# A change to a kernel

A Trainium2 kernel in raw Bass for eight cores. Each change is traced through the code before it is run; then its result is given, and at the end why.

## The inputs

From the reference program:

~~~python
kernel_name = 'mk_sandwich_d1_jaxref_4096_957ae6'
~~~

The reference program's inputs, by name, type and shape, before any split over the cores:

~~~text
L0_attn_u: float32 [4, 4096, 4096]
L0_attn_Lambda_ri: float32 [64, 2]
L0_attn_p_ri: float32 [64, 2]
L0_attn_q_ri: float32 [64, 2]
L0_attn_Vc_ri: float32 [64, 64, 2]
L0_attn_Ct_ri: float32 [1, 64, 2]
L0_attn_Bp: float32 [64, 1]
L0_attn_D: float32 [1]
L0_attn_log_step: float32 [1]
L0_ffn_gate_qweight: int32 [512, 11008]
L0_ffn_gate_scales: float32 [32, 11008]
L0_ffn_gate_qzeros: int32 [32, 1376]
L0_ffn_gate_g_idx: int32 [4096]
L0_ffn_up_qweight: int32 [512, 11008]
L0_ffn_up_scales: float32 [32, 11008]
L0_ffn_up_qzeros: int32 [32, 1376]
L0_ffn_up_g_idx: int32 [4096]
L0_ffn_down_qweight: int32 [1376, 4096]
L0_ffn_down_scales: float32 [86, 4096]
L0_ffn_down_qzeros: int32 [86, 512]
L0_ffn_down_g_idx: int32 [11008]
~~~

## The kernel

This version passes the check below. Parts that the changes do not touch are left out, as marked.

~~~python
import numpy as np
import ml_dtypes
import concourse.bass as bass
import concourse.mybir as mybir
from concourse.bass_utils import run_bass_kernel_spmd
F32 = mybir.dt.float32
BF16 = mybir.dt.bfloat16
U16 = mybir.dt.uint16
AF = mybir.ActivationFunctionType
ALU = mybir.AluOpType
P = 128
D = 4096
TOK = 2048
NT = TOK // P
INTER = 11008
NCH = INTER // P
EPS = 1e-5
NPL = 4
NG = 8
NBANK = 5
GB = [5, 6, 3, 4]
UB = [0, 1, 2, 7]
XSB = 7
NGRP = 22
RING = 4
NMG = 8
NKB = 11
TGW = 16384
UNITS = [(mg, kb) for mg in range(NMG) for kb in range(NKB)]
REM = [(0, 0), (2, 0), (0, 1), (2, 1), (1, 0), (1, 1)]
def inter_order():
    out = []
    for c in range(NCH):
        p = np.arange(P)
        if c < 80:
            kb, r = divmod(c, 8)
            s, h = divmod(r, 2)
            out.append(1024 * kb + 8 * p + 4 * h + s)
        else:
            third, nib = REM[c - 80]
            out.append(10240 + 2 * (128 * third + p) + nib)
    return np.concatenate(out)
def build_program():
    nc = bass.Bass("TRN2", target_bir_lowering=False)
    def dram_in(name, shape, dt):
        return nc.dram_tensor(name, list(shape), dt, kind="ExternalInput")
    x_h = dram_in("x", [TOK, D], F32)
# ... lines 48 to 64 left out
    out_h = nc.dram_tensor("out", [TOK, D], F32, kind="ExternalOutput")
    x1_h = nc.dram_tensor("x1_scr", [TOK, D], F32, kind="Internal")
    kpad_h = nc.dram_tensor("kpad_scr", [4224], BF16, kind="Internal")
    zc_h = {m: nc.dram_tensor("zc_" + m, [NCH, D], U16, kind="Internal") for m in "gu"}
    zcd_h = nc.dram_tensor("zc_d", [NCH, D], U16, kind="Internal")
    hs_h = nc.dram_tensor("h_scr", [4, P, NCH, 512], BF16, kind="Internal")
    wd_h = nc.dram_tensor("wd_scr", [NMG, P, NCH, 512], BF16, kind="Internal")
    base = (nc.sbuf_base + 31) // 32 * 32
    top = nc.sbuf_top
    def sba(name, shape, dt, at):
        nbytes = int(np.prod(shape[1:])) * mybir.dt.size(dt)
        assert at % 32 == 0 and base + at + nbytes <= top, (name, at, nbytes)
        return nc.alloc_sbuf_tensor_at(name, list(shape), dt, offset=base + at)
    def run(start, end):
        cur = [start]
        def place(name, shape, dt):
            at = (cur[0] + 31) // 32 * 32
            cur[0] = at + int(np.prod(shape[1:])) * mybir.dt.size(dt)
            assert cur[0] <= end, (name, cur[0], end)
            return sba(name, shape, dt, at)
        return place
    XT = 3936
    R0 = XT + 131072
    keep = run(0, XT)
    ident = keep("ident", [P, P], BF16)
# ... lines 90 to 99 left out
    xt = sba("xt", [P, 65536], BF16, XT)
    xps = xt[:].ap[0][0]
    def xt_ap(col, dims):
        return bass.AP(xt[:].tensor, xt[:].offset + col, [[xps, P]] + dims)
    def ubf(c):
        return xt[:, 3 * TGW + c * 512 + 256:3 * TGW + c * 512 + 384]
    def uT(c):
        return xt[:, 3 * TGW + c * 512 + 384:3 * TGW + c * 512 + 512]
    pa = run(XT, XT + 32768)
    tan = pa("tan_s", [P, 2048], F32)
    dd = pa("dd", [P, 2048], F32)
# ... lines 111 to 143 left out
    toep = sba("toep", [P, D], BF16, R0)
    xb = [sba(f"xb{i}", [P, D], F32, R0 + 8192 + 16384 * i) for i in range(3)]
# ... lines 146 to 171 left out
    pbank = [nc.psum_tensor(f"pb{i}", [P, 512], F32).__enter__() for i in range(8)]
    def pbf(i):
        return pbank[i][:].bitcast(BF16)
    def colap(t, off, dims, rows=P):
        a = t[:]
        return bass.AP(a.tensor, a.offset + off, [[a.ap[0][0], rows]] + dims)
    def twice(t, n):
        return colap(t, 0, [[0, 2], [1, n]])
    sems = {}
    for nm in ["d_par", "d_tn0", "d_tn1", "d_tn2", "d_tn3", "d_tab", "d_id", "d_z", "d_zst", "d_kp", "d_t0", "d_t1", "d_t2", "d_t3",
               "d_x00", "d_x01", "d_x10", "d_x11", "d_x20", "d_x21",
               "d_x1s0", "d_x1s1",
               "d_g0", "d_g1", "d_u0", "d_u1", "d_wl", "d_h85", "d_wst", "d_hst",
               "d_hl0", "d_hl1", "d_hl2", "d_hl3",
               "d_r0", "d_r1", "d_r2", "d_r3", "d_xw0", "d_xw1", "d_xe0", "d_xe1",
               "p_a", "p_u", "p_conv", "p_xs", "p_g", "p_up", "p_d",
               "v_seq", "v_a", "v_dd", "v_vec", "v_rec", "v_z", "v_s1", "v_y", "v_s2", "v_x1", "v_s3",
               "v_wg", "v_wu", "v_wd", "v_h", "v_s4", "v_f",
               "a_seq", "a_a", "a_s1", "a_un", "a_uT", "a_r2", "a_nbx", "a_x1n", "a_xt",
               "a_silu", "a_ev", "a_f"]:
        sems[nm] = nc.alloc_semaphore(name=nm)
    for q in range(NGRP):
        sems[f"d_h{q}"] = nc.alloc_semaphore(name=f"d_h{q}")
    for tt in range(4):
        for q in range(4):
            sems[f"d_o{tt}_{q}"] = nc.alloc_semaphore(name=f"d_o{tt}_{q}")
    S = type("S", (), sems)
    d_x = [[S.d_x00, S.d_x01], [S.d_x10, S.d_x11], [S.d_x20, S.d_x21]]
    d_tn = [S.d_tn0, S.d_tn1, S.d_tn2, S.d_tn3]
    d_t = [S.d_t0, S.d_t1, S.d_t2, S.d_t3]
    d_x1s = [S.d_x1s0, S.d_x1s1]
    d_w = {"g": [S.d_g0, S.d_g1], "u": [S.d_u0, S.d_u1]}
    d_hl = [S.d_hl0, S.d_hl1, S.d_hl2, S.d_hl3]
    d_r = [S.d_r0, S.d_r1, S.d_r2, S.d_r3]
# ... lines 206 to 212 left out
    def W(eng, tag, sem, val):
        if val <= 0 or seen.get((tag, sem.name), 0) >= val:
            return
        seen[(tag, sem.name)] = val
        eng.wait_ge(sem, val)
    def n_g(t, g):
        return NG * t + NG - g
    def tg_outer(m, i):
        return (m == "g" and i == 0) or (m == "u" and i == NCH - 1)
    def n_plane(m, i, s):
        if s == NPL - 1:
            return 7 * i + 7
        return 7 * i + (4 + s if tg_outer(m, i) else 1 + s)
    def n_bank(m, i, tg):
        if tg_outer(m, i) and tg < 3:
            return 7 * i + tg + 1
        return 7 * i + 4 + tg
    def n_wgrp(M, q):
        return 25 * M + (25 if q == NGRP - 1 else q + 1)
    def n_obank(M, tt):
        return 25 * M + 22 + tt
    def extra(i):
        return 1 <= i <= 6
    def units_by(i):
        return min(len(UNITS), i + 1 + min(i, 6))
    blk = nc.Block().__enter__()
    @blk.sync
    def _(sy):
        sy.dma_start(out=ssm[:], in_=sp_h.ap()).then_inc(S.d_par, 16)
        sy.dma_start(out=vct[:], in_=vct_h.ap()).then_inc(S.d_par, 16)
        sy.dma_start(out=bp[:], in_=bp_h.ap()).then_inc(S.d_par, 16)
        for p in range(4):
            sy.dma_start(out=tan[0:64, 512 * p:512 * p + 512],
                         in_=bass.AP(tan_h, 512 * p, [[0, 64], [1, 512]])
                         ).then_inc(d_tn[p], 16)
        sy.dma_start(out=tab128[:], in_=tab128_h.ap()).then_inc(S.d_tab, 16)
        sy.dma_start(out=tab32[:], in_=tab32_h.ap()).then_inc(S.d_tab, 16)
        sy.dma_start(out=ident[:], in_=idb_h.ap()).then_inc(S.d_id, 16)
        sy.dma_start(out=bass.AP(kpad_h, 0, [[P, 1], [1, P]]),
                     in_=zero_h.ap()).then_inc(S.d_kp, 16)
        def load_x(t):
            for h in range(2):
                sy.dma_start(out=xb[t % 3][:, 2048 * h:2048 * h + 2048],
                             in_=bass.AP(x_h, t * P * D + 2048 * h, [[D, P], [1, 2048]])
                             ).then_inc(d_x[t % 3][h], 16)
        load_x(0)
        for m in "gu":
            sy.dma_start(out=zs[m][:], in_=zq_h[m].ap()).then_inc(S.d_z, 16)
        sy.dma_start(out=zsd[:], in_=zqd_h.ap()).then_inc(S.d_z, 16)
        load_x(1)
        sy.wait_ge(S.v_a, 5)
        sy.dma_start(out=bass.AP(kpad_h, P, [[P, 32], [1, P]]),
                     in_=ktb[:]).then_inc(S.d_kp, 16)
        sy.wait_ge(S.d_kp, 32)
        for k in range(4):
            sy.dma_start(out=toep[:, 1024 * k:1024 * k + 1024],
                         in_=bass.AP(kpad_h, 1 + 1024 * k, [[1, P], [1, 1024]])
                         ).then_inc(d_t[k], 16)
        load_x(2)
        def store_x1(t, h):
            sy.wait_ge(S.v_x1, 4 * t + 2 * h + 2)
            sy.dma_start(out=bass.AP(x1_h, t * P * D + 2048 * h, [[D, P], [1, 2048]]),
                         in_=xb[t % 3][:, 2048 * h:2048 * h + 2048]
                         ).then_inc(d_x1s[h], 16)
        def load_w(m, i):
            W(sy, "sy", v_w[m], NPL * (i - 1))
            ds = d_w[m][i % 2]
            sy.dma_start(out=qw[m][i % 2][:],
                         in_=bass.AP(qw_h[m], i * P * 1024, [[1024, P], [1, 1024]])
                         ).then_inc(ds, 16)
            sy.dma_start(out=sc[m][i % 2][:],
                         in_=bass.AP(sc_h[m], i * D, [[512, 8], [0, 16], [1, 512]])
                         ).then_inc(ds, 16)
            sy.dma_start(out=zz[m][i % 2][:],
                         in_=bass.AP(zc_h[m], i * D, [[512, 8], [0, 16], [1, 512]])
                         ).then_inc(ds, 16)
        sy.wait_ge(S.v_z, 3)
        for m in "gu":
            sy.dma_start(out=bass.AP(zc_h[m], 0, [[32, P], [D, NCH], [1, 32]]),
                         in_=zu[m][:]).then_inc(S.d_zst, 16)
        sy.dma_start(out=bass.AP(zcd_h, 0, [[2752, P], [1, 2752]]),
                     in_=zud[:]).then_inc(S.d_zst, 16)
        for m_ in range(NT):
            store_x1(m_, 0)
            store_x1(m_, 1)
            if m_ + 3 < NT:
                for h in range(2):
                    sy.wait_ge(d_x1s[h], 16 * (m_ + 1))
                sy.wait_ge(S.a_x1n, 4 * m_ + 4)
                load_x(m_ + 3)
            if m_ == NT - 3:
                sy.wait_ge(S.d_zst, 48)
                for h in range(2):
                    sy.wait_ge(d_x1s[h], 16 * (m_ + 1))
                sy.wait_ge(S.a_x1n, 4 * m_ + 4)
                load_w("g", 0)
            if m_ == NT - 2:
                for h in range(2):
                    sy.wait_ge(d_x1s[h], 16 * (m_ + 1))
                sy.wait_ge(S.a_x1n, 4 * m_ + 4)
                load_w("u", 0)
        for h in range(2):
            sy.wait_ge(d_x1s[h], 16 * NT)
        sy.wait_ge(S.a_x1n, 4 * NT)
        def load_unit(u):
            mg, kb = UNITS[u]
            sy.dma_start(out=qd[:], in_=bass.AP(qd_h, (mg * NKB + kb) * P * 1024,
                                                [[1024, P], [1, 1024]])
                         ).then_inc(S.d_wl, 16)
            if kb < 10:
                at = 8 * kb * D + 512 * mg
                sy.dma_start(out=sd[:, 0:512],
                             in_=bass.AP(sd_h, at, [[D, 8], [0, 16], [1, 512]])
                             ).then_inc(S.d_wl, 16)
                sy.dma_start(out=zd[:, 0:512],
                             in_=bass.AP(zcd_h, at, [[D, 8], [0, 16], [1, 512]])
                             ).then_inc(S.d_wl, 16)
                return
            for k, third in enumerate((0, 2, 1)):
                at = (80 + 2 * third) * D + 512 * mg
                sy.dma_start(out=sd[:, 512 * k:512 * k + 512],
                             in_=bass.AP(sd_h, at, [[D, 2], [0, 64], [1, 512]])
                             ).then_inc(S.d_wl, 16)
                sy.dma_start(out=zd[:, 512 * k:512 * k + 512],
                             in_=bass.AP(zcd_h, at, [[D, 2], [0, 64], [1, 512]])
                             ).then_inc(S.d_wl, 16)
        def store_unit(u):
            mg, kb = UNITS[u]
            n = 8 if kb < 10 else 6
            sy.wait_ge(S.v_wd, NPL * (u + 1))
            sy.dma_start(out=bass.AP(wd_h, mg * P * NCH * 512 + 8 * kb * 512,
                                     [[NCH * 512, P], [1, 512 * n]]),
                         in_=wdo[:, 0:512 * n]).then_inc(S.d_wst, 16)
        def store_h(i):
            sy.wait_ge(S.v_h, 4 * i + 4)
            sy.dma_start(out=bass.AP(hs_h, 512 * i, [[NCH * 512, P], [P * NCH * 512, 4], [1, 512]]),
                         in_=hT[:].rearrange("p (a b) -> p a b", a=4)).then_inc(S.d_hst, 16)
        def load_ring(n):
            M, q = divmod(n, NGRP)
            if n >= RING:
                W(sy, "sy", S.p_d, n_wgrp((n - RING) // NGRP, (n - RING) % NGRP))
            wide = min(4, NCH - 4 * q) * 512
            sy.dma_start(out=ring[n % RING][:, 0:wide],
                         in_=bass.AP(wd_h, (M % NMG) * P * NCH * 512 + q * 2048,
                                     [[NCH * 512, P], [1, wide]])
                         ).then_inc(d_r[n % RING], 16)
        def load_h(b, q):
            wide = min(4, NCH - 4 * q) * 512
            sy.dma_start(out=hb[:, q * 2048:q * 2048 + wide],
                         in_=bass.AP(hs_h, b * P * NCH * 512 + q * 2048,
                                     [[NCH * 512, P], [1, wide]])
                         ).then_inc(d_h[q], 16)
# ... lines 365 to 386 left out
        sy.dma_start(out=hb[:, 512 * (NCH - 2):512 * (NCH - 1)],
                     in_=bass.AP(hs_h, 512 * (NCH - 2), [[NCH * 512, P], [1, 512]])
                     ).then_inc(d_h[NGRP - 1], 16)
        for tg in range(4):
# ... lines 391 to 407 left out
                    nh += 1
    @blk.gpsimd
    def _(g):
        for h in range(2):
            g.wait_ge(d_x1s[h], 16 * NT)
        g.wait_ge(S.p_up, 7 * NCH)
        g.wait_ge(S.v_h, 4 * NCH)
        g.wait_ge(S.d_wst, 16 * len(UNITS))
        def load_xrow(j, q):
            g.dma_start(out=xrow[j % 2][:, 1024 * q:1024 * q + 1024],
                        in_=bass.AP(x1_h, j * P * D + 1024 * q, [[D, P], [1, 1024]])
                        ).then_inc(d_xw[j % 2], 16)
        def store_out(j, q):
            g.wait_ge(S.v_f, 2 * j + q // 2 + 1)
            g.dma_start(out=bass.AP(out_h, j * P * D + 1024 * q, [[D, P], [1, 1024]]),
                        in_=orow[j % 4][:, 1024 * q:1024 * q + 1024]
                        ).then_inc(d_o[j % 4][q], 16)
        for tt in range(2):
            for q in range(4):
                g.wait_ge(S.p_d, n_wgrp(1, 8 * tt + 2 * q + 1))
                load_xrow(tt, q)
        for b in range(3):
            for tt in range(2):
                g.wait_ge(S.v_f, 2 * (4 * b + tt) + 2)
                for q in range(4):
                    g.wait_ge(S.p_d, n_wgrp(NMG * (b + 1), 8 * tt + 2 * q + 1))
                    load_xrow(4 * b + tt + 2, q)
                    if q == 3:
                        store_out(4 * b + tt, 0)
            for q in range(4):
                for tt in range(2 if q == 0 else 0, 4):
                    if q > 0:
                        g.wait_ge(S.p_d, n_wgrp(NMG * (b + 1) + q, 3 + 4 * tt))
                    store_out(4 * b + tt, q)
            for tt in range(2):
                for q in range(4):
                    g.wait_ge(S.p_d, n_wgrp(NMG * (b + 1) + 4, 8 * tt + 2 * q + 1))
                    load_xrow(4 * b + 4 + tt, q)
        for k in range(2):
            for q in range(4):
                g.wait_ge(S.p_d, n_wgrp(4 * NMG - 1, 3 + 4 * k + q))
                g.dma_start(out=xlast[k][:, 1024 * q:1024 * q + 1024],
                            in_=bass.AP(x1_h, (14 + k) * P * D + 1024 * q, [[D, P], [1, 1024]])
                            ).then_inc(d_xe[k], 16)
        for tt in range(4):
            for q in range(4):
                store_out(12 + tt, q)
        for tt in range(4):
            for q in range(4):
                g.wait_ge(d_o[tt][q], 64)
    @blk.scalar
    def _(sc_):
        seq = 0
        for p in range(4):
            sc_.dma_start(out=tan[64:128, 512 * p:512 * p + 512],
                          in_=bass.AP(tan_h, 2048 + 512 * p, [[0, 64], [1, 512]])
                          ).then_inc(d_tn[p], 16)
        sc_.wait_ge(S.d_par, 48)
        sc_.activation(out=step[:], in_=ssm[:, 10:11], func=AF.Exp).then_inc(S.a_a, 1)
        for p in range(4):
            sc_.wait_ge(S.v_dd, p + 1)
            sc_.activation(out=den[:, 512 * p:512 * p + 512], in_=dd[:, 512 * p:512 * p + 512],
                           func=AF.Square).then_inc(S.a_a, 1)
        def norm_u(t):
            nonlocal seq
            sc_.wait_ge(S.v_s1, t + 1)
            sc_.activation(out=r1[:, t:t + 1], in_=mv1[:, 2 * t + 1:2 * t + 2], func=AF.Ln,
                           bias=eps_t[:, 0:1]).then_inc(S.a_seq, 1)
            seq += 1
            sc_.wait_ge(S.a_seq, seq)
            sc_.activation(out=r1[:, t:t + 1], in_=r1[:, t:t + 1], func=AF.Exp,
                           scale=-0.5).then_inc(S.a_seq, 1)
            seq += 1
            sc_.wait_ge(S.a_seq, seq)
            sc_.mul(b1[:, t:t + 1], nm1[:, t:t + 1], r1[:, t:t + 1]).then_inc(S.a_seq, 1)
            seq += 1
            sc_.mul(s1[:, t:t + 1], ssm[:, 11:12], r1[:, t:t + 1]).then_inc(S.a_s1, 1)
            sc_.wait_ge(S.a_seq, seq)
            W(sc_, "a", S.p_u, NG * t)
            for h in (1, 0):
                sc_.activation(out=xt_ap(3 * TGW + 383 + 8192 * h, [[512, 16], [-1, 128]]),
                               in_=xb[t % 3][:, 2048 * h:2048 * h + 2048].rearrange(
                                   "p (a b) -> p a b", a=16),
                               func=AF.Identity, scale=r1[:, t:t + 1],
                               bias=b1[:, t:t + 1]).then_inc(S.a_un, 1)
        def copy_u(t, g):
            W(sc_, "a", S.p_u, n_g(t, g))
            if t > 0:
                W(sc_, "a", S.p_conv, n_g(t - 1, g))
            sc_.activation(out=xt_ap(3 * TGW + 4 * g * 512 + 384, [[512, 4], [1, 128]]),
                           in_=pbf(5 + g % 2)[:, 0:512].rearrange("p (a b) -> p a b", a=4),
                           func=AF.Identity).then_inc(S.a_uT, 1)
        def copy_x(t, s):
            sc_.wait_ge(S.p_xs, 4 * t + s + 1)
            W(sc_, "a", S.d_zst, 48)
            if t == NT - 2:
                W(sc_, "a", S.p_u, NG * NT)
            if t == NT - 1:
                W(sc_, "a", S.p_conv, NG * NT)
            sc_.activation(out=xt_ap((t // 4) * TGW + s * 512 + (t % 4) * 128,
                                     [[2048, 8], [1, 128]]),
                           in_=pbf(XSB).rearrange("p (a b) -> p a b", a=8),
                           func=AF.Identity).then_inc(S.a_xt, 1)
        def scale_y(t):
            nonlocal seq
            sc_.wait_ge(S.v_s2, t + 1)
            sc_.activation(out=r2[:, t:t + 1], in_=mv2[:, 2 * t + 1:2 * t + 2], func=AF.Ln,
                           bias=eps_t[:, 0:1]).then_inc(S.a_seq, 1)
            seq += 1
            sc_.wait_ge(S.a_seq, seq)
            sc_.activation(out=r2[:, t:t + 1], in_=r2[:, t:t + 1], func=AF.Exp,
                           scale=-0.5).then_inc(S.a_r2, 1)
            sc_.wait_ge(S.a_r2, t + 1)
            sc_.mul(nbx[:, t:t + 1], nm2[:, t:t + 1], r2[:, t:t + 1]).then_inc(S.a_nbx, 1)
        def norm_x1(t):
            nonlocal seq
            sc_.wait_ge(S.v_s3, t + 1)
            sc_.activation(out=r3[:, t:t + 1], in_=mv3[:, 2 * t + 1:2 * t + 2], func=AF.Ln,
                           bias=eps_t[:, 0:1]).then_inc(S.a_seq, 1)
            seq += 1
            sc_.wait_ge(S.a_seq, seq)
            sc_.activation(out=r3[:, t:t + 1], in_=r3[:, t:t + 1], func=AF.Exp,
                           scale=-0.5).then_inc(S.a_seq, 1)
            seq += 1
            sc_.wait_ge(S.a_seq, seq)
            sc_.mul(b3[:, t:t + 1], nm3[:, t:t + 1], r3[:, t:t + 1]).then_inc(S.a_seq, 1)
            seq += 1
            sc_.wait_ge(S.a_seq, seq)
        def part_x1(t, q):
            W(sc_, "a", S.p_xs, 4 * t + q - 1)
            sc_.activation(out=x1n[q % 2][:], in_=xb[t % 3][:, 1024 * q:1024 * q + 1024],
                           func=AF.Identity, scale=r3[:, t:t + 1],
                           bias=b3[:, t:t + 1]).then_inc(S.a_x1n, 1)
        norm_u(0)
        for g in range(NG - 1, -1, -1):
            copy_u(0, g)
        for t in range(NT + 1):
            if t >= 1:
                scale_y(t - 1)
            if t + 1 < NT:
                norm_u(t + 1)
            more = t + 1 < NT
            if more:
                copy_u(t + 1, 7)
                copy_u(t + 1, 6)
            if t >= 1:
                norm_x1(t - 1)
                part_x1(t - 1, 0)
                part_x1(t - 1, 1)
            if more:
                copy_u(t + 1, 5)
                copy_u(t + 1, 4)
            if t >= 1:
                copy_x(t - 1, 0)
                part_x1(t - 1, 2)
            if more:
                copy_u(t + 1, 3)
            if t >= 1:
                copy_x(t - 1, 1)
                part_x1(t - 1, 3)
            if more:
                copy_u(t + 1, 2)
            if t >= 1:
                copy_x(t - 1, 2)
            if more:
                copy_u(t + 1, 1)
            if t >= 1:
                copy_x(t - 1, 3)
            if more:
                copy_u(t + 1, 0)
        for i in range(NCH):
            for tg in range(4):
                sc_.wait_ge(S.p_g, n_bank("g", i, tg))
                W(sc_, "a", S.v_h, 4 * (i - 1) + tg + 1)
                sc_.activation(out=silu[tg][:], in_=pbank[GB[tg]][:],
                               func=AF.Silu).then_inc(S.a_silu, 1)
        for b in range(4):
            for mg in range(NMG):
                M = b * NMG + mg
                banks = GB if M % 2 == 0 else UB
                for tt in range(4):
                    sc_.wait_ge(S.p_d, n_obank(M, tt))
                    if M == 0:
                        W(sc_, "a", S.p_up, 7 * NCH)
# ... lines 592 to 595 left out
                    sc_.activation(out=orow[tt][:, 512 * mg:512 * mg + 512],
                                   in_=pbank[banks[tt]][:],
                                   func=AF.Identity).then_inc(S.a_ev, 1)
            for tt in range(4):
                j = 4 * b + tt
                sc_.wait_ge(S.v_s4, j + 1)
                sc_.activation(out=r4[:, j:j + 1], in_=mv4[:, 2 * j + 1:2 * j + 2], func=AF.Ln,
                               bias=eps_t[:, 0:1]).then_inc(S.a_seq, 1)
                seq += 1
                sc_.wait_ge(S.a_seq, seq)
                sc_.activation(out=r4[:, j:j + 1], in_=r4[:, j:j + 1], func=AF.Exp,
                               scale=-0.5).then_inc(S.a_seq, 1)
                seq += 1
                sc_.wait_ge(S.a_seq, seq)
                W(sc_, "a", S.a_nbx, j + 1)
                sc_.activation(out=c4[:, j:j + 1], in_=nm4[:, j:j + 1], func=AF.Identity,
                               scale=r4[:, j:j + 1], bias=nbx[:, j:j + 1]).then_inc(S.a_seq, 1)
                seq += 1
                sc_.wait_ge(S.a_seq, seq)
                for h in range(2):
                    half = orow[tt][:, 2048 * h:2048 * h + 2048]
# ... lines 617 to 619 left out
    def _(v):
        seq = 0
        def self_tick(inst):
            nonlocal seq
            inst.then_inc(S.v_seq, 1)
            seq += 1
        self_tick(v.memset(eps_t[:], EPS))
        self_tick(v.memset(vr2[:], 0.0))
        self_tick(v.memset(vd2[:], 0.0))
        v.wait_ge(S.a_a, 1)
        self_tick(v.tensor_scalar(out=sig[:], in0=step[:], scalar1=0.5, scalar2=None, op0=ALU.mult))
        self_tick(v.tensor_scalar(out=nsig[:], in0=step[:], scalar1=-0.5, scalar2=None, op0=ALU.mult))
# ... lines 632 to 649 left out
        def p22(i):
            return colap(pr4[i], 0, [[2, 2], [1, 2]])
# ... lines 652 to 670 left out
        def stats_x(t):
            for h in range(2):
                v.wait_ge(d_x[t % 3][h], 16 * (t // 3 + 1))
                for k in range(4 * h, 4 * h + 4):
                    self_tick(v.bn_stats(out=st1[t % 2][:, 6 * k:6 * k + 6],
                                         in_=xb[t % 3][:, 512 * k:512 * k + 512]))
            v.wait_ge(S.v_seq, seq)
            self_tick(v.bn_aggr(out=mv1[:, 2 * t:2 * t + 2], in_=st1[t % 2][:]))
            v.wait_ge(S.v_seq, seq)
            v.tensor_scalar(out=nm1[:, t:t + 1], in0=mv1[:, 2 * t:2 * t + 1], scalar1=-1.0,
                            scalar2=None, op0=ALU.mult).then_inc(S.v_s1, 1)
# ... lines 682 to 694 left out
        def kc(k):
            return colap(kk, k, [[8, 32]])
# ... lines 697 to 766 left out
        def stats_y(t):
            v.wait_ge(S.v_seq, seq)
            self_tick(v.bn_aggr(out=mv2[:, 2 * t:2 * t + 2], in_=st2[t % 2][:]))
            v.wait_ge(S.v_seq, seq)
            v.tensor_scalar(out=nm2[:, t:t + 1], in0=mv2[:, 2 * t:2 * t + 1], scalar1=-1.0,
                            scalar2=None, op0=ALU.mult).then_inc(S.v_s2, 1)
# ... lines 773 to 789 left out
        def take_y(t):
            v.wait_ge(S.a_s1, t + 1)
            for g in range(NG - 1, -1, -1):
                n = n_g(t, g)
                cut = yb[:, 512 * g:512 * g + 512]
                v.wait_ge(S.p_conv, n)
                v.scalar_tensor_tensor(out=cut, in0=xb[t % 3][:, 512 * g:512 * g + 512],
                                       scalar=s1[:, t:t + 1],
                                       in1=pbank[(n - 1) % NBANK][:],
                                       op0=ALU.mult, op1=ALU.add).then_inc(S.v_y, 1)
                v.wait_ge(S.v_y, n)
                self_tick(v.bn_stats(out=st2[t % 2][:, 6 * g:6 * g + 6], in_=cut))
        def pair(t, at=0):
            return t[:, at:at + 1024].rearrange("p (a b) -> p a b", a=2)
        def unpack(out, src, s):
            self_tick(v.tensor_scalar(out=out, in0=src, scalar1=4 * s, scalar2=15,
                                      op0=ALU.logical_shift_right, op1=ALU.bitwise_and))
# ... lines 807 to 865 left out
        def make_h(i):
            if i > 0:
                v.wait_ge(S.d_hst, 16 * i)
            for tg in range(4):
                v.wait_ge(S.a_silu, 4 * i + tg + 1)
                v.wait_ge(S.p_up, n_bank("u", i, tg))
                v.tensor_tensor(out=hT[:, 512 * tg:512 * tg + 512], in0=silu[tg][:],
                                in1=pbank[UB[tg]][:], op=ALU.mult).then_inc(S.v_h, 1)
# ... lines 874 to 897 left out
        for b in range(4):
            for mg in range(NMG):
                M = b * NMG + mg
# ... lines 901 to 926 left out
    def _(te):
        te.wait_ge(S.d_par, 48)
        te.matmul(pbank[1][:, 0:1], vct[:, 0:P], bp[:], start=True, stop=True)
        te.matmul(pbank[1][:, 1:2], vct[:, P:2 * P], bp[:], start=True,
                  stop=True).then_inc(S.p_a, 1)
        te.wait_ge(S.v_vec, 2)
        for p in range(4):
            te.wait_ge(S.v_rec, p + 1)
            for l0 in range(4 * p, 4 * p + 4):
                o = pbank[0][:, 16 * l0:16 * l0 + 16]
                te.matmul(o, rr[:, P * l0:P * l0 + P], vr2[:], start=True, stop=False)
                inst = te.matmul(o, dr[:, P * l0:P * l0 + P], vd2[:], start=False, stop=True)
        inst.then_inc(S.p_a, 1)
        te.wait_ge(S.d_tab, 32)
        te.wait_ge(S.v_a, 3)
        te.matmul(pbank[2][0:32, 0:256], aa[0][:], tab128[:, 32:288], start=True, stop=False)
        te.matmul(pbank[2][0:32, 0:256], aa[1][:], tab128[:, 288:544], start=False,
                  stop=True).then_inc(S.p_a, 1)
        te.wait_ge(S.v_a, 4)
        for k, gk in enumerate((0, 1, 2, 2)):
            inst = te.matmul(pbank[3][0:32, 0:P], tab32[:, 32 * gk:32 * gk + 32],
                             m12[:, P * k:P * k + P], start=(k == 0), stop=(k == 3))
        inst.then_inc(S.p_a, 1)
        te.wait_ge(S.d_id, 16)
        def turn_u(t, g):
            W(te, "p", S.a_un, 2 * t + (1 if g >= 4 else 2))
            W(te, "p", S.a_uT, n_g(t, g) - 2)
            for k in range(4):
                inst = te.transpose(pbf(5 + g % 2)[:, P * k:P * k + P], ubf(4 * g + k), ident[:])
            inst.then_inc(S.p_u, 1)
        def turn_x(t, s):
            W(te, "p", S.a_x1n, 4 * t + s + 1)
            W(te, "p", S.a_xt, 4 * t + s)
            for k in range(8):
                at = 4 * (k % 2) + k // 2
                inst = te.transpose(pbf(XSB)[:, P * k:P * k + P],
                                    x1n[s % 2][:, at:at + 1017:8], ident[:])
            inst.then_inc(S.p_xs, 1)
        def conv(t, g):
            n = n_g(t, g)
            bank = pbank[(n - 1) % NBANK]
            W(te, "p", S.v_y, n - NBANK)
            for c in range(4 * g - 1, -1, -1):
                W(te, "p", S.a_uT, n_g(t, c // 4))
                for k in range((4 * g - c + 3) // 8 + 1):
                    W(te, "p", d_t[k], 16)
                te.matmul(bank[:], uT(c), toep[:, P * (4 * g - c):P * (4 * g - c) + 512],
                          start=(c == 4 * g - 1), stop=False)
            for k in range(4):
                W(te, "p", S.a_uT, n_g(t, g))
                inst = te.matmul(bank[:, P * k:512], uT(4 * g + k), toep[:, 0:512 - P * k],
                                 start=(g == 0 and k == 0), stop=(k == 3))
            inst.then_inc(S.p_conv, 1)
        for g in range(NG - 1, -1, -1):
            turn_u(0, g)
        for t in range(NT):
            more = t + 1 < NT
            conv(t, 7)
            conv(t, 6)
            if more:
                turn_u(t + 1, 7)
            conv(t, 5)
            if more:
                turn_u(t + 1, 6)
            conv(t, 4)
            if more:
                turn_u(t + 1, 5)
            for g in (3, 2, 1, 0):
                conv(t, g)
                if more and g > 0:
                    turn_u(t + 1, g + 1)
                if t >= 1 and g > 0:
                    turn_x(t - 1, 3 - g)
            if more:
                turn_u(t + 1, 1)
            if t >= 1:
                turn_x(t - 1, 3)
            if more:
                turn_u(t + 1, 0)
        def mm(m, i, s, c, tg):
            bank = pbank[(GB if m == "g" else UB)[tg]]
            return te.matmul(bank[:], wt[m][:, P * c:P * c + P],
                             xt[:, TGW * tg + 512 * c:TGW * tg + 512 * c + 512],
                             start=(c == 0), stop=(c == 31))
        def product(m, i):
            free, gone = (S.a_silu, 4 * (i - 1)) if m == "g" else (S.v_h, 4 * (i - 1))
            for c in range(32):
                W(te, "p", v_w[m], NPL * i + c // 8 + 1)
                for tg in range(4):
                    if c == 0 and i > 0:
                        W(te, "p", free, gone + tg + 1)
                    inst = mm(m, i, c // 8, c, tg)
                    if c == 31 or (c % 8 == 7 and tg == 3):
                        inst.then_inc(p_c[m], 1)
        def product_by_bank(m, i, tg):
            if i > 0:
                W(te, "p", S.a_silu if m == "g" else S.v_h, 4 * (i - 1) + tg + 1)
            for c in range(32):
                W(te, "p", v_w[m], NPL * i + c // 8 + 1)
                inst = mm(m, i, c // 8, c, tg)
                if c == 31 or (c % 8 == 7 and tg == 3):
                    inst.then_inc(p_c[m], 1)
        te.wait_ge(S.v_y, NG * NT)
        for tg in range(3):
            te.wait_ge(S.a_xt, 16 * tg + 16)
            product_by_bank("g", 0, tg)
        for s in range(4):
            turn_x(NT - 1, s)
        te.wait_ge(S.a_xt, 64)
        product_by_bank("g", 0, 3)
        product("u", 0)
# ... lines 1038 to 1041 left out
        for tg in range(4):
            product_by_bank("u", NCH - 1, tg)
        n = 0
        for b in range(4):
            for mg in range(NMG):
                M = b * NMG + mg
# ... lines 1048 to 1101 left out
_NC_CACHE = {}
def layout_gate(qweight, scales, qzeros, order):
    q = np.ascontiguousarray(qweight[:, order]).view(np.uint16)
    q = q.reshape(4, P, NCH, P, 2).transpose(2, 1, 4, 0, 3)
    s = scales[:, order].reshape(4, 8, NCH, P).transpose(2, 1, 0, 3)
    main = np.ascontiguousarray(qzeros[:, 0:1280]).view(np.uint16)
    main = main.reshape(4, 8, 10, 4, 32, 2).transpose(1, 0, 3, 2, 5, 4).reshape(P, 20, 32)
    tail = np.ascontiguousarray(qzeros[:, 1280:1376]).view(np.uint8)
    tail = tail.reshape(4, 8, 3, 4, 32).transpose(1, 0, 3, 2, 4).reshape(P, 3, 32)
    tail = tail[:, [0, 2, 1], :].astype(np.uint16)
    z = np.concatenate([main, tail], axis=1)
    return (np.ascontiguousarray(q).reshape(NCH, P, 1024),
            np.ascontiguousarray(s).reshape(NCH, D), np.ascontiguousarray(z).reshape(P, 736))
def layout_down(qweight, qzeros):
    main = np.ascontiguousarray(qweight[0:1280]).view(np.uint16)
    main = main.reshape(10, P, NMG, 512, 2).transpose(2, 0, 1, 4, 3)
    tail = np.ascontiguousarray(qweight[1280:1376]).view(np.uint8).reshape(96, D, 4)
    tail = np.ascontiguousarray(tail.transpose(0, 2, 1)).reshape(3, P, NMG, 512)
    low = np.ascontiguousarray(np.stack([tail[0], tail[1]], axis=-1)).view(np.uint16)[..., 0]
    high = tail[2].astype(np.uint16)
    tail = np.stack([low, high], axis=2).transpose(1, 0, 2, 3)[:, None]
    q = np.concatenate([main, tail], axis=1)
    z = np.ascontiguousarray(qzeros).view(np.uint16)
    return np.ascontiguousarray(q).reshape(NMG, NKB, P, 1024), z.reshape(P, 688)
# ... lines 1126 to 1132 left out
    def arr(name, dt, shape):
        return np.ascontiguousarray(np.asarray(inputs[name]).reshape(shape), dt)
# ... lines 1135 to 1167 left out
~~~

## The check

Each version is built for the chip and then run in the instruction-level simulator with its race detector on. The run must end, and the outputs must be finite and agree with the reference within bounds. A version can fail by a data race, a semaphore race, a deadlock, NaN or inf, wrong values, a read of memory that it has not written, or a refusal by the build. The simulator fills memory that was never written with NaN and refuses most reads of bytes that still belong to an earlier tile. The race detector takes semaphore waits and drains, with what follows from them, as order. Queue order serves between TensorE's matmuls and transposes, except in the row-tile case below; on another engine it does not order a compute instruction's write after an earlier compute instruction's read, whatever the distance. It also counts as data races, when nothing orders them, two engines on one PSUM bank and 32-partition quadrant, reads included; two matmuls from different row tiles of one tiling mode into one bank and quadrant; and two Pool instructions in which different Q7 cores both read or both write the same 16 partitions, the cores being counted from each operand's start partition. A wait on an engine's compute instruction covers its earlier compute instructions. Most reads of SBUF or PSUM bytes last written under another tensor's name are refused, padding included.

## Change 1, to the kernel above

~~~diff
--- before.py
+++ after.py
@@ -17,10 +17,12 @@
 EPS = 1e-5
 NPL = 4
 NG = 8
-NBANK = 5
+NBANK = 7
 GB = [5, 6, 3, 4]
 UB = [0, 1, 2, 7]
 XSB = 7
+PIECE = [(24, 32), (16, 24), (8, 16), (4, 8), (0, 4)]
+PIECE_OF = [next(p for p, (lo, hi) in enumerate(PIECE) if lo <= c < hi) for c in range(32)]
 NGRP = 22
 RING = 4
 NMG = 8
@@ -101,10 +103,13 @@
     xps = xt[:].ap[0][0]
     def xt_ap(col, dims):
         return bass.AP(xt[:].tensor, xt[:].offset + col, [[xps, P]] + dims)
-    def ubf(c):
-        return xt[:, 3 * TGW + c * 512 + 256:3 * TGW + c * 512 + 384]
+    UB0, UT0 = 3 * TGW + 2 * D, 3 * TGW + 3 * D
     def uT(c):
-        return xt[:, 3 * TGW + c * 512 + 384:3 * TGW + c * 512 + 512]
+        return xt[:, UT0 + P * c:UT0 + P * c + P]
+    def x1T(tg, c):
+        if tg < 3:
+            return xt[:, TGW * tg + 512 * c:TGW * tg + 512 * c + 512]
+        return xt_ap(3 * TGW + P * c, [[D, 4], [1, P]])
     pa = run(XT, XT + 32768)
     tan = pa("tan_s", [P, 2048], F32)
     dd = pa("dd", [P, 2048], F32)
@@ -178,16 +183,17 @@
     def twice(t, n):
         return colap(t, 0, [[0, 2], [1, n]])
     sems = {}
-    for nm in ["d_par", "d_tn0", "d_tn1", "d_tn2", "d_tn3", "d_tab", "d_id", "d_z", "d_zst", "d_kp", "d_t0", "d_t1", "d_t2", "d_t3",
+    for nm in ["d_par", "d_tn0", "d_tn1", "d_tn2", "d_tn3", "d_tab", "d_z", "d_zst", "d_kp", "d_t0", "d_t1", "d_t2", "d_t3",
                "d_x00", "d_x01", "d_x10", "d_x11", "d_x20", "d_x21",
-               "d_x1s0", "d_x1s1",
+               "d_s00", "d_s01", "d_s10", "d_s11", "d_s20", "d_s21",
                "d_g0", "d_g1", "d_u0", "d_u1", "d_wl", "d_h85", "d_wst", "d_hst",
                "d_hl0", "d_hl1", "d_hl2", "d_hl3",
                "d_r0", "d_r1", "d_r2", "d_r3", "d_xw0", "d_xw1", "d_xe0", "d_xe1",
-               "p_a", "p_u", "p_conv", "p_xs", "p_g", "p_up", "p_d",
+               "d_ut0", "d_ut1", "d_ut2", "d_ut3", "d_ut4", "d_id",
+               "p_a", "p_conv", "p_xs", "p_g", "p_up", "p_d",
                "v_seq", "v_a", "v_dd", "v_vec", "v_rec", "v_z", "v_s1", "v_y", "v_s2", "v_x1", "v_s3",
                "v_wg", "v_wu", "v_wd", "v_h", "v_s4", "v_f",
-               "a_seq", "a_a", "a_s1", "a_un", "a_uT", "a_r2", "a_nbx", "a_x1n", "a_xt",
+               "a_seq", "a_a", "a_s1", "a_un", "a_r2", "a_nbx", "a_x1n", "a_xt",
                "a_silu", "a_ev", "a_f"]:
         sems[nm] = nc.alloc_semaphore(name=nm)
     for q in range(NGRP):
@@ -199,7 +205,8 @@
     d_x = [[S.d_x00, S.d_x01], [S.d_x10, S.d_x11], [S.d_x20, S.d_x21]]
     d_tn = [S.d_tn0, S.d_tn1, S.d_tn2, S.d_tn3]
     d_t = [S.d_t0, S.d_t1, S.d_t2, S.d_t3]
-    d_x1s = [S.d_x1s0, S.d_x1s1]
+    d_ut = [S.d_ut0, S.d_ut1, S.d_ut2, S.d_ut3, S.d_ut4]
+    d_x1s = [[S.d_s00, S.d_s01], [S.d_s10, S.d_s11], [S.d_s20, S.d_s21]]
     d_w = {"g": [S.d_g0, S.d_g1], "u": [S.d_u0, S.d_u1]}
     d_hl = [S.d_hl0, S.d_hl1, S.d_hl2, S.d_hl3]
     d_r = [S.d_r0, S.d_r1, S.d_r2, S.d_r3]
@@ -250,16 +257,18 @@
         sy.dma_start(out=ident[:], in_=idb_h.ap()).then_inc(S.d_id, 16)
         sy.dma_start(out=bass.AP(kpad_h, 0, [[P, 1], [1, P]]),
                      in_=zero_h.ap()).then_inc(S.d_kp, 16)
-        def load_x(t):
-            for h in range(2):
-                sy.dma_start(out=xb[t % 3][:, 2048 * h:2048 * h + 2048],
-                             in_=bass.AP(x_h, t * P * D + 2048 * h, [[D, P], [1, 2048]])
-                             ).then_inc(d_x[t % 3][h], 16)
-        load_x(0)
         for m in "gu":
             sy.dma_start(out=zs[m][:], in_=zq_h[m].ap()).then_inc(S.d_z, 16)
         sy.dma_start(out=zsd[:], in_=zqd_h.ap()).then_inc(S.d_z, 16)
-        load_x(1)
+        def turn_u(t, p):
+            lo, hi = PIECE[p]
+            W(sy, "sy", S.a_un, 2 * t + (1 if lo >= 16 else 2))
+            W(sy, "sy", S.p_conv, n_g(t - 1, lo // 4))
+            sy.dma_start(out=xt_ap(UT0 + P * lo, [[P, hi - lo], [1, P]]),
+                         in_=xt[:, UB0 + P * lo:UB0 + P * hi],
+                         transpose=True).then_inc(d_ut[p], 16)
+        for p in range(5):
+            turn_u(0, p)
         sy.wait_ge(S.v_a, 5)
         sy.dma_start(out=bass.AP(kpad_h, P, [[P, 32], [1, P]]),
                      in_=ktb[:]).then_inc(S.d_kp, 16)
@@ -268,12 +277,6 @@
             sy.dma_start(out=toep[:, 1024 * k:1024 * k + 1024],
                          in_=bass.AP(kpad_h, 1 + 1024 * k, [[1, P], [1, 1024]])
                          ).then_inc(d_t[k], 16)
-        load_x(2)
-        def store_x1(t, h):
-            sy.wait_ge(S.v_x1, 4 * t + 2 * h + 2)
-            sy.dma_start(out=bass.AP(x1_h, t * P * D + 2048 * h, [[D, P], [1, 2048]]),
-                         in_=xb[t % 3][:, 2048 * h:2048 * h + 2048]
-                         ).then_inc(d_x1s[h], 16)
         def load_w(m, i):
             W(sy, "sy", v_w[m], NPL * (i - 1))
             ds = d_w[m][i % 2]
@@ -292,27 +295,21 @@
                          in_=zu[m][:]).then_inc(S.d_zst, 16)
         sy.dma_start(out=bass.AP(zcd_h, 0, [[2752, P], [1, 2752]]),
                      in_=zud[:]).then_inc(S.d_zst, 16)
-        for m_ in range(NT):
-            store_x1(m_, 0)
-            store_x1(m_, 1)
-            if m_ + 3 < NT:
+        for t in range(NT):
+            if t == NT - 1:
                 for h in range(2):
-                    sy.wait_ge(d_x1s[h], 16 * (m_ + 1))
-                sy.wait_ge(S.a_x1n, 4 * m_ + 4)
-                load_x(m_ + 3)
-            if m_ == NT - 3:
-                sy.wait_ge(S.d_zst, 48)
-                for h in range(2):
-                    sy.wait_ge(d_x1s[h], 16 * (m_ + 1))
-                sy.wait_ge(S.a_x1n, 4 * m_ + 4)
+                    sy.wait_ge(d_x1s[1][h], 16 * 5)
+                sy.wait_ge(S.a_x1n, 4 * (NT - 2))
                 load_w("g", 0)
-            if m_ == NT - 2:
-                for h in range(2):
-                    sy.wait_ge(d_x1s[h], 16 * (m_ + 1))
-                sy.wait_ge(S.a_x1n, 4 * m_ + 4)
-                load_w("u", 0)
+            if t + 1 < NT:
+                for p in range(5):
+                    turn_u(t + 1, p)
         for h in range(2):
-            sy.wait_ge(d_x1s[h], 16 * NT)
+            sy.wait_ge(d_x1s[2][h], 16 * 5)
+        sy.wait_ge(S.a_x1n, 4 * (NT - 1))
+        load_w("u", 0)
+        for h in range(2):
+            sy.wait_ge(d_x1s[0][h], 16 * 6)
         sy.wait_ge(S.a_x1n, 4 * NT)
         def load_unit(u):
             mg, kb = UNITS[u]
@@ -408,8 +405,33 @@
                     nh += 1
     @blk.gpsimd
     def _(g):
+        def load_x(t):
+            for h in range(2):
+                g.dma_start(out=xb[t % 3][:, 2048 * h:2048 * h + 2048],
+                            in_=bass.AP(x_h, t * P * D + 2048 * h, [[D, P], [1, 2048]])
+                            ).then_inc(d_x[t % 3][h], 16)
+        def store_x1(t, h):
+            g.wait_ge(S.v_x1, 4 * t + 2 * h + 2)
+            g.dma_start(out=bass.AP(x1_h, t * P * D + 2048 * h, [[D, P], [1, 2048]]),
+                        in_=xb[t % 3][:, 2048 * h:2048 * h + 2048]
+                        ).then_inc(d_x1s[t % 3][h], 16)
+        g.wait_ge(d_tn[3], 32)
+        load_x(0)
+        load_x(1)
+        for t in range(NT):
+            if t == 0:
+                g.wait_ge(d_t[3], 16)
+                load_x(2)
+            store_x1(t, 0)
+            store_x1(t, 1)
+            if t + 3 < NT:
+                for h in range(2):
+                    g.wait_ge(d_x1s[t % 3][h], 16 * (t // 3 + 1))
+                g.wait_ge(S.a_x1n, 4 * t + 4)
+                load_x(t + 3)
         for h in range(2):
-            g.wait_ge(d_x1s[h], 16 * NT)
+            for k in range(3):
+                g.wait_ge(d_x1s[k][h], 16 * (6 if k == 0 else 5))
         g.wait_ge(S.p_up, 7 * NCH)
         g.wait_ge(S.v_h, 4 * NCH)
         g.wait_ge(S.d_wst, 16 * len(UNITS))
@@ -483,31 +505,14 @@
             seq += 1
             sc_.mul(s1[:, t:t + 1], ssm[:, 11:12], r1[:, t:t + 1]).then_inc(S.a_s1, 1)
             sc_.wait_ge(S.a_seq, seq)
-            W(sc_, "a", S.p_u, NG * t)
+            for p in range(5):
+                W(sc_, "a", d_ut[p], 16 * t)
             for h in (1, 0):
-                sc_.activation(out=xt_ap(3 * TGW + 383 + 8192 * h, [[512, 16], [-1, 128]]),
+                sc_.activation(out=xt_ap(UB0 + P - 1 + 2048 * h, [[P, 16], [-1, P]]),
                                in_=xb[t % 3][:, 2048 * h:2048 * h + 2048].rearrange(
                                    "p (a b) -> p a b", a=16),
                                func=AF.Identity, scale=r1[:, t:t + 1],
                                bias=b1[:, t:t + 1]).then_inc(S.a_un, 1)
-        def copy_u(t, g):
-            W(sc_, "a", S.p_u, n_g(t, g))
-            if t > 0:
-                W(sc_, "a", S.p_conv, n_g(t - 1, g))
-            sc_.activation(out=xt_ap(3 * TGW + 4 * g * 512 + 384, [[512, 4], [1, 128]]),
-                           in_=pbf(5 + g % 2)[:, 0:512].rearrange("p (a b) -> p a b", a=4),
-                           func=AF.Identity).then_inc(S.a_uT, 1)
-        def copy_x(t, s):
-            sc_.wait_ge(S.p_xs, 4 * t + s + 1)
-            W(sc_, "a", S.d_zst, 48)
-            if t == NT - 2:
-                W(sc_, "a", S.p_u, NG * NT)
-            if t == NT - 1:
-                W(sc_, "a", S.p_conv, NG * NT)
-            sc_.activation(out=xt_ap((t // 4) * TGW + s * 512 + (t % 4) * 128,
-                                     [[2048, 8], [1, 128]]),
-                           in_=pbf(XSB).rearrange("p (a b) -> p a b", a=8),
-                           func=AF.Identity).then_inc(S.a_xt, 1)
         def scale_y(t):
             nonlocal seq
             sc_.wait_ge(S.v_s2, t + 1)
@@ -533,48 +538,41 @@
             sc_.mul(b3[:, t:t + 1], nm3[:, t:t + 1], r3[:, t:t + 1]).then_inc(S.a_seq, 1)
             seq += 1
             sc_.wait_ge(S.a_seq, seq)
+        def copy_x(t, s):
+            sc_.wait_ge(S.p_xs, 4 * t + s + 1)
+            W(sc_, "a", S.d_zst, 48)
+            if t == NT - 2:
+                for p in range(5):
+                    W(sc_, "a", d_ut[p], 16 * NT)
+            if t == NT - 1:
+                W(sc_, "a", S.p_conv, NG * NT)
+            if t < 12:
+                to = xt_ap((t // 4) * TGW + s * 512 + (t % 4) * P, [[2048, 8], [1, P]])
+            else:
+                to = xt_ap(3 * TGW + (t % 4) * D + s * P, [[512, 8], [1, P]])
+            sc_.activation(out=to, in_=pbf(XSB).rearrange("p (a b) -> p a b", a=8),
+                           func=AF.Identity).then_inc(S.a_xt, 1)
         def part_x1(t, q):
             W(sc_, "a", S.p_xs, 4 * t + q - 1)
             sc_.activation(out=x1n[q % 2][:], in_=xb[t % 3][:, 1024 * q:1024 * q + 1024],
                            func=AF.Identity, scale=r3[:, t:t + 1],
                            bias=b3[:, t:t + 1]).then_inc(S.a_x1n, 1)
         norm_u(0)
-        for g in range(NG - 1, -1, -1):
-            copy_u(0, g)
         for t in range(NT + 1):
             if t >= 1:
                 scale_y(t - 1)
             if t + 1 < NT:
                 norm_u(t + 1)
-            more = t + 1 < NT
-            if more:
-                copy_u(t + 1, 7)
-                copy_u(t + 1, 6)
             if t >= 1:
                 norm_x1(t - 1)
                 part_x1(t - 1, 0)
                 part_x1(t - 1, 1)
-            if more:
-                copy_u(t + 1, 5)
-                copy_u(t + 1, 4)
-            if t >= 1:
                 copy_x(t - 1, 0)
                 part_x1(t - 1, 2)
-            if more:
-                copy_u(t + 1, 3)
-            if t >= 1:
                 copy_x(t - 1, 1)
                 part_x1(t - 1, 3)
-            if more:
-                copy_u(t + 1, 2)
-            if t >= 1:
                 copy_x(t - 1, 2)
-            if more:
-                copy_u(t + 1, 1)
-            if t >= 1:
                 copy_x(t - 1, 3)
-            if more:
-                copy_u(t + 1, 0)
         for i in range(NCH):
             for tg in range(4):
                 sc_.wait_ge(S.p_g, n_bank("g", i, tg))
@@ -948,12 +946,6 @@
                              m12[:, P * k:P * k + P], start=(k == 0), stop=(k == 3))
         inst.then_inc(S.p_a, 1)
         te.wait_ge(S.d_id, 16)
-        def turn_u(t, g):
-            W(te, "p", S.a_un, 2 * t + (1 if g >= 4 else 2))
-            W(te, "p", S.a_uT, n_g(t, g) - 2)
-            for k in range(4):
-                inst = te.transpose(pbf(5 + g % 2)[:, P * k:P * k + P], ubf(4 * g + k), ident[:])
-            inst.then_inc(S.p_u, 1)
         def turn_x(t, s):
             W(te, "p", S.a_x1n, 4 * t + s + 1)
             W(te, "p", S.a_xt, 4 * t + s)
@@ -966,47 +958,32 @@
             n = n_g(t, g)
             bank = pbank[(n - 1) % NBANK]
             W(te, "p", S.v_y, n - NBANK)
-            for c in range(4 * g - 1, -1, -1):
-                W(te, "p", S.a_uT, n_g(t, c // 4))
+            full = [c for c in range(4 * g - 1, -1, -1) if c >= 4 or g == 1]
+            last = [c for c in range(3, -1, -1) if g > 1]
+            def whole(c, start=False, stop=False):
+                W(te, "p", d_ut[PIECE_OF[c]], 16 * (t + 1))
                 for k in range((4 * g - c + 3) // 8 + 1):
                     W(te, "p", d_t[k], 16)
-                te.matmul(bank[:], uT(c), toep[:, P * (4 * g - c):P * (4 * g - c) + 512],
-                          start=(c == 4 * g - 1), stop=False)
+                return te.matmul(bank[:], uT(c), toep[:, P * (4 * g - c):P * (4 * g - c) + 512],
+                                 start=start, stop=stop)
+            for c in full:
+                whole(c, start=(c == 4 * g - 1))
             for k in range(4):
-                W(te, "p", S.a_uT, n_g(t, g))
+                W(te, "p", d_ut[PIECE_OF[4 * g + k]], 16 * (t + 1))
                 inst = te.matmul(bank[:, P * k:512], uT(4 * g + k), toep[:, 0:512 - P * k],
-                                 start=(g == 0 and k == 0), stop=(k == 3))
+                                 start=(g == 0 and k == 0), stop=(k == 3 and not last))
+            for c in last:
+                inst = whole(c, stop=(c == 0))
             inst.then_inc(S.p_conv, 1)
-        for g in range(NG - 1, -1, -1):
-            turn_u(0, g)
         for t in range(NT):
-            more = t + 1 < NT
-            conv(t, 7)
-            conv(t, 6)
-            if more:
-                turn_u(t + 1, 7)
-            conv(t, 5)
-            if more:
-                turn_u(t + 1, 6)
-            conv(t, 4)
-            if more:
-                turn_u(t + 1, 5)
-            for g in (3, 2, 1, 0):
+            for g in range(NG - 1, -1, -1):
                 conv(t, g)
-                if more and g > 0:
-                    turn_u(t + 1, g + 1)
-                if t >= 1 and g > 0:
+                if t >= 1 and g < 4:
                     turn_x(t - 1, 3 - g)
-            if more:
-                turn_u(t + 1, 1)
-            if t >= 1:
-                turn_x(t - 1, 3)
-            if more:
-                turn_u(t + 1, 0)
         def mm(m, i, s, c, tg):
             bank = pbank[(GB if m == "g" else UB)[tg]]
             return te.matmul(bank[:], wt[m][:, P * c:P * c + P],
-                             xt[:, TGW * tg + 512 * c:TGW * tg + 512 * c + 512],
+                             x1T(tg, c),
                              start=(c == 0), stop=(c == 31))
         def product(m, i):
             free, gone = (S.a_silu, 4 * (i - 1)) if m == "g" else (S.v_h, 4 * (i - 1))
~~~

### Trace

1. Hunks in order.
- Constants: `NBANK` 5 to 7; `PIECE` and `PIECE_OF` split 32 chunks into five pieces.
- Layout in `xt`: `UB0 = 3*TGW+8192`, `UT0 = 3*TGW+12288`; `x1T` gives token group 3 a stride of `D` per tile.
- Semaphores: `d_ut0..4` and six `d_s*` added; `p_u`, `a_uT`, `d_x1s0/1` gone; `d_id` moved.
- SP: loses `load_x`/`store_x1`, gains `turn_u` by DMA transpose; `load_w` moved.
- Pool: gains `load_x`/`store_x1`.
- ACT: `copy_u` removed, `norm_u` and `copy_x` re-aimed.
- PE: `turn_u` removed, `conv` reordered, `mm` reads `x1T`.

2. Layout. `xt` has 65536 columns and `3*TGW` is 49152. UB covers 57344..61439 and UT 61440..65535, so the end is exact. Tiles 12, 13, 14, 15 of group 3 start at 49152, 53248, 57344, 61440. Tile 14 therefore lands on UB and tile 15 on UT. `copy_x` writes chunk 4a+s at `512*a + 128*s`, and `x1T` reads chunk c at `P*c`: equal. For t < 12 the old address is unchanged.

3. Is UB overwritten while a transpose reads it? `norm_u(t)` has `W(sc_, "a", d_ut[p], 16 * t)` for all five pieces, so every transpose of t-1 has landed. At t=0 the value is 0 and UB has no earlier reader. `copy_x(14)` waits for `16 * NT` = 256 on each: closed.

4. Does the transpose read finished UB? ACT writes h=1 first (chunks 16..31, `a_un` 2t+1), then h=0 (2t+2). Pieces 0 and 1 have lo 24 and 16 and wait 2t+1; pieces 2 to 4 wait 2t+2. That matches.

5. Does a transpose overwrite UT under PE? Chunk c is last read by `conv(t-1, c//4)`, as g runs 7 to 0. The wait is `n_g(t-1, lo//4)`: for piece 0, g=6; for piece 4, g=0. At t=1, piece 4 waits `p_conv` 8, the end of conv(0,0). The increment is on the last matmul of each conv, the new tail of `last` included. `copy_x(15)` waits `p_conv` 128. Nothing reads UT afterwards under the old meaning.

6. `d_ut` counts. `whole` and the triangle wait `16*(t+1)` per chunk's piece. The next transpose on that semaphore is issued only after `p_conv` of conv(t), which follows PE's own wait, so one DMA per semaphore is in flight. The Trainium skill's DMA page warns that two in flight on one semaphore can meet a wait early; that cannot occur here.

7. `conv` flags. g=7: full = 27..4, start at 27; triangle without stop; last = 3..0, stop at 0. g=2: full = 7..4, start at 7. g=1: full = 3..0, last empty, stop at k=3. g=0: full empty, start at k=0 over all 512 columns. Every column gets a start first. The `d_t` waits span up to k=3 for c=0, g=7, where `toep` ends at column 4096. The reordered sum is only an fp32 rounding change.

8. Banks. n runs over banks 0..6, with `v_y` n-7 as the reuse wait, and `take_y` uses the same `(n - 1) % NBANK`. Bank 7 stays with `turn_x`. Banks 5 and 6 no longer take transposes. `GB` products start after `v_y` 128; `product("u", 0)` uses bank 7 after `a_xt` 64. Setup results in banks 0..3 precede `d_t`, which follows `v_a` 5.

9. Removed: `sy.wait_ge(S.d_zst, 48)` before `load_w("g", 0)`, which reads `zc_h`. Is that DRAM read now unordered? SP waits `a_x1n` 56. ACT runs `copy_x(0,0)`, with `W(sc_, "a", S.d_zst, 48)`, before `part_x1(0,2)`. So `a_x1n` 56 implies all three stores landed, transitively. The question closes through ACT.

10. `load_w` overlays. Old g load waited through tile 13, so its space includes xb[1]. New: `d_x1s[1]` at 80 is tiles 1,4,7,10,13, and `a_x1n` 56. For u: `d_x1s[2]` 80 ends at tile 14, with `a_x1n` 60. Then `d_x1s[0]` 96 (six tiles) and 64. The old g load could not touch xb[0] or xb[2], since tiles 15 and 14 were still live there.

11. Pool loads. Before `load_x(t+3)` into xb[t%3]: store count `16*(t//3+1)` and `a_x1n` 4t+4. Tile 0: 16; tile 12: 80. `d_tn[3]` reaches 32 from SP and ACT. `load_x(2)` waits `d_t[3]`, hence `v_a` 5, as before. Final waits 6, 5, 5 times 16 are right. These are SWDGE copies without transpose, which is allowed.

12. Deadlock. SP now holds toep behind `turn_u(0)`, hence `v_s1` 1 and `load_x(0)`; Pool loads that after `d_tn` only. DVE's order around `kernel` is partly left out, but `stats_x(0)` needs no toep. `turn_u(1)` sits behind `v_z` 3. Formerly `copy_x(0,0)` needed `d_zst`, and `turn_x(0,1)`, before conv(1,1), needed `a_xt` 1; so `v_z` 3 already had to precede the end of `take_y(1)`, whose printed body holds no unpacking. Thus unpacking comes before `take_y(1)` and needs no conv(1).

13. Middle trip t=5. ACT: `scale_y(4)`, then `norm_u(6)`, needing `d_ut` 96, i.e. `turn_u(5)`, i.e. conv(4) complete, already implied by `v_s2` 5. PE's `turn_x(4,0)` follows conv(5,3) and needs `a_x1n` 17, after `norm_u(6)`, which needs nothing of conv(5). The same ACT order of `norm_u` before `norm_x1` existed before. No cycle. On the last trip PE runs `turn_x(14,s)` in t=15 and `turn_x(15,s)` later, as before.

14. Transpose legality. It is bf16, issued from SP, SBUF destination, 128 partitions, and 32-byte alignment holds (`XT` 3936 = 123*32, columns multiples of 128). All transposes are one SP stream, so the two-stream corruption in the Trainium skill's DMA page does not arise. Output `[128, n, 128]` as n blocks is the natural block transpose; the skill does not spell out the multi-block operand form, nor a 3-D moving operand `[[D,4],[1,P]]` against a 512-column output. 4×128 equals 512 and partitions come from dim 0, so neither breaks a stated rule.

15. Stray names. Printed code no longer uses `p_u`, `a_uT` or `ubf`; `d_id` is still defined and waited. Semaphores total about 123.

16. Weighing. No race, miscount or cycle was found. The riskiest new access is the DMA write into UT, closed by `W(sy, "sy", S.p_conv, n_g(t - 1, lo // 4))`. What remains is builder acceptance and block order of the transpose. The forecast is a pass.

Verdict before the run: it passes the check (chance of passing: 76 in 100).

### Result

The version passed the check.

## Why change 1 passed

A near version failed with a data race:

~~~text
RaceCondition: Single-core race (core 0)
WRITE(zz_g0_141) without proper synchronization with prior op READ(xb1_122) which is Activation instruction #299, but this WRITE is only synchronized with Activation instructions through #298. The current op is SDMA packets on HWDGE queue of SP (qSPDynamicHW) engines 0,1,2,3,4,5,6,7 (#104 on engine 0).
Prior Instruction I-4334 : ACT Activation out=[dt.bfloat16@x1n1_126_set:[[1024, 128], [1, 1024]]] in=[dt.float32@xb1_122_set+3072:[[4096, 128], [1, 1024]], dt.float32@b3_61_set+13:[[16, 128], [1, 1]], dt.float32@r3_56_set+13:[[16, 128], [1, 1]], 0] func=ActivationFunctionType.Identity  update:S[a_x1n]++1
[cut]
~~~

From that version to this one:

~~~diff
--- before.py
+++ after.py
@@ -300,4 +300,5 @@
                 for h in range(2):
                     sy.wait_ge(d_x1s[1][h], 16 * 5)
+                sy.wait_ge(S.a_x1n, 4 * (NT - 2))
                 load_w("g", 0)
             if t + 1 < NT:
@@ -306,4 +307,5 @@
         for h in range(2):
             sy.wait_ge(d_x1s[2][h], 16 * 5)
+        sy.wait_ge(S.a_x1n, 4 * (NT - 1))
         load_w("u", 0)
         for h in range(2):
~~~

The easiest place to break was the reuse of the `xb` buffers as weight space. The change moves the x1 stores to Pool and rewrites SP's waits before `load_w("g", 0)`. SP must wait for the last readers of tile 13 in `xb[1]`, which are the store DMA and ScalarE. The store DMA is covered by `sy.wait_ge(d_x1s[1][h], 16 * 5)`. ScalarE's `part_x1(13, 3)` is covered only by `sy.wait_ge(S.a_x1n, 4 * (NT - 2))`, which is 56, the count after tiles 0 to 13.

The near version lacks that line. Its message names `WRITE(zz_g0_141)` against ScalarE's read of `xb1` at +3072 with `b3` and `r3` at +13, which is that last quarter of tile 13. It says the write is ordered only through #298. The printed waits explain this: `turn_u(15, 4)` waits `p_conv` 120, and TensorE reaches it after `turn_x(13, 2)`, which needs `a_x1n` 55 and `a_xt` 54. So #298 is likely `copy_x(13, 1)`, and the next ScalarE instruction is the unordered read.

The rule, from the check, is that between engines only semaphore waits and drains, with what follows from them, count as order. In the starting kernel `sy.wait_ge(S.a_x1n, 4 * m_ + 4)` at tile 13 gave the same 56. The second restored line does the same for tile 14 with 60; no run shows its fault alone.

The trace in hindsight. The forecast was right. Step 10 decided it: it matched `load_w("g", 0)` with `d_x1s[1]` 80 and `a_x1n` 56, and inferred that the g load's space includes `xb[1]`, which the message confirms. Step 12 rested on VectorE code that is left out, namely the unpacking before `v_z` and the order around `kernel`. Step 14 left the block form of the transpose and the three-dimensional moving operand open. The result settles these for the build and simulator; on the chip they are not run.

To carry over. When DMA stores move to another queue and a buffer is reused under another name, check that the reusing load waits for each reader of the old bytes: the store's own semaphore and the compute engine's last count, here `a_x1n` 56.
